# A change to a kernel

A Trainium2 kernel in raw Bass. Each change is traced through the code before it is run; then its result is given, and at the end why.

## The inputs

The reference program's inputs, by name, type and shape:

~~~text
L0_attn_x: float32 [8, 256, 256]
L0_attn_Wq: float32 [256, 2048]
L0_attn_bq: float32 [2048]
L0_attn_Wk: float32 [256, 512]
L0_attn_bk: float32 [512]
L0_attn_Wv: float32 [256, 512]
L0_attn_bv: float32 [512]
L0_attn_Wo: float32 [2048, 256]
L0_attn_bo: float32 [256]
L0_ffn_router_w: float32 [64, 256]
L0_ffn_w1: float32 [64, 96, 256]
L0_ffn_v1: float32 [64, 96, 256]
L0_ffn_w2: float32 [64, 96, 256]
~~~

## The kernel

This version passes the check below. Parts that the changes do not touch are left out, as marked.

~~~python
import concourse.bass as bass
from concourse import mybir
from contextlib import ExitStack, contextmanager
import numpy as np
B, S, D = 8, 256, 256
P = 128
T = B * S
TILES = T // P
KD = D // P
H, DH, KV = 16, 128, 4
G = H // KV
E, F, C = 64, 96, 32
EG = 4
GROUPS = E // EG
ROW = D + E
BLOCKS = 4
BT = T // BLOCKS
EPS = 1e-5
SCALE = 1.0 / float(np.sqrt(DH))
LOWEST = -3.0e38
# ... lines 21 to 34 stand in the diff
    def add(self, n=1):
        self.fixed += n
        return self.now()
    def now(self, back=0):
        value = self.fixed - back
        return value if self.turn is None else self.turn + value
@contextmanager
def turns(engine, count, rates):
    with engine.Fori(0, count) as i:
        before = [t.fixed for t, _ in rates]
# ... lines 45 to 47 left out
        for (t, per), was in zip(rates, before):
            assert t.fixed - was == per, (t.fixed - was, per)
    for t, per in rates:
        t.fixed += per * (count - 1)
        t.turn = None
def macaron_kernel(nc, x_in, wq_in, bq_in, wk_in, bk_in, wv_in, bv_in, wo_in, bo_in, router_in, up_in, down_in, out):
    f32, f32r, i32, u32 = mybir.dt.float32, mybir.dt.float32r, mybir.dt.int32, mybir.dt.uint32
    ALU, ACT, AX = mybir.AluOpType, mybir.ActivationFunctionType, mybir.AxisListType
    ds = bass.ds
    table = nc.dram_tensor("token_table", (T + 1, ROW), f32).ap()
    ctx = ExitStack()
    with ctx:
        def sem(name):
            return ctx.enter_context(nc.semaphore(name))
        def sb(stack, name, shape, dt=f32):
# ... lines 63 to 69 stand in the diff
        bk = sb(ctx, "bk", [P, KV])
        bv = sb(ctx, "bv", [P, KV])
        bo = sb(ctx, "bo", [P, KD])
        warmed = sb(ctx, "warmed", [P, 1])
        stats = sb(ctx, "stats", [P, TILES, 6])
        ln = sb(ctx, "ln", [P, 6, TILES])
        mean, rstd = ln[:, 0, :], ln[:, 1, :]
        slot_token = sb(ctx, "slot_token", [P, GROUPS])
        slot_index = sb(ctx, "slot_index", [P, GROUPS], u32)
        slot_weight = sb(ctx, "slot_weight", [P, GROUPS])
        held_token = sb(ctx, "held_token", [P, GROUPS])
        last_token = sb(ctx, "last_token", [P, 2])
        limit = sb(ctx, "limit", [1, 1], i32)
        zero_row = sb(ctx, "zero_row", [1, ROW])
        negmax, rowsum, rowinv = (sb(ctx, name, [P, 2, 4]) for name in ("negmax", "rowsum", "rowinv"))
        UP, DOWN = EG * KD * 2 * F, EG * D
        def homes(stack, name, count):
            ups, downs = sb(stack, f"up_{name}", [P, count, UP]), sb(stack, f"down_{name}", [P, count, DOWN])
            return [(ups[:, n, :].rearrange("p (j k f) -> p j k f", j=EG, k=KD), downs[:, n, :].rearrange("p (j d) -> p j d", j=EG),
                     sem(f"loaded_{name}{n}")) for n in range(count)]
        with ExitStack() as lent:
            homes_q = homes(lent, "q", 4)
        with ExitStack() as lent:
# ... lines 93 to 97 left out
            wv_raw = sb(lent, "wv_raw", [P, KD, KV * DH])
        wq = [sb(ctx, f"wq_{n}", [P, KD, H * DH], f32r) for n in ("hi", "lo")]
        wk = [sb(ctx, f"wk_{n}", [P, KD, KV * DH], f32r) for n in ("hi", "lo")]
        wv = [sb(ctx, f"wv_{n}", [P, KD, KV * DH], f32r) for n in ("hi", "lo")]
        with ExitStack() as lent:
            homes_o = homes(lent, "o", 3)
        with ExitStack() as lent:
            sb(lent, "place_of_wo_hi", [P, H, D])
            wo_raw = sb(lent, "wo_raw", [P, H, D])
        wo = [sb(ctx, f"wo_{n}", [P, H, D], f32r) for n in ("hi", "lo")]
        moe = ExitStack()
        with moe:
            homes_r = homes(moe, "r", 4)
# ... lines 111 to 118 stand in the diff
                xn = sb(router, "xn", [P, TILES, D])
                xnT = sb(router, "xnT", [P, 2, 2, KD, P])
                logitsT = sb(router, "logitsT", [E, 4 * P])
                logits = sb(router, "logits", [P, TILES, E])
                top8 = sb(router, "top8", [P, TILES, 8])
                struck = sb(router, "struck", [P, TILES, E])
                chosen = sb(router, "chosen", [P, TILES // 2, 2, E])
                expw = sb(router, "expw", [P, TILES, E])
                wsum = sb(router, "wsum", [P, 2, TILES])
                exp8 = sb(router, "exp8", [P, TILES, 8])
                key_i32 = sb(router, "key_i32", [P, T // 2], i32)
                key_of_column = sb(router, "key_of_column", [P, T // 2])
                keys = sb(router, "keys", [P, T // 2])
# ... lines 132 to 145 stand in the diff
            xn4 = sb(attention, "xn4", [P, 4, D])
            xT = [sb(attention, f"xT_{n}", [P, KD, BT], f32r) for n in ("hi", "lo")]
# ... lines 148 to 150 left out
            probs = sb(attention, "probs", [P, 2, 4, S])
            probsT = [sb(attention, f"probsT_{n}", [P, 2, 2, S], f32r) for n in ("hi", "lo")]
# ... lines 153 to 159 stand in the diff
        wk_loaded, wq_loaded, wv_loaded, wo_loaded = (sem(f"{name}_loaded") for name in ("wk", "wq", "wv", "wo"))
        weights_high = sem("weights_high")
        weights_split = sem("weights_split")
        bq_scaled = sem("bq_scaled")
        constants = sem("constants")
        key_raw = sem("key_raw")
        key_ready = sem("key_ready")
        setup_link = sem("setup_link")
# ... lines 168 to 189 left out
        gathered = [sem(f"gathered{n}") for n in range(RING)]
        slotsT_raw = sem("slotsT_raw")
        slotsT_ready = sem("slotsT_ready")
        up_done = sem("up_done")
        gate_ready = sem("gate_ready")
# ... lines 195 to 197 left out
        down_done = sem("down_done")
        weight_ready = sem("weight_ready")
        y_high = sem("y_high")
# ... lines 201 to 219 stand in the diff
        work_high = sem("work_high")
        work_taken = sem("work_taken")
# ... lines 222 to 230 left out
        y_ready = sem("y_ready")
        attention_done = sem("attention_done")
# ... lines 233 to 239 stand in the diff
            return layer_homes[layer][g]
        def loads_before(layer, g):
            place = home(layer, g)[2]
            return sum(home(l, n)[2] is place for l in range(2) for n in range(GROUPS) if (l, n) <= (layer, g))
# ... lines 244 to 250 left out
        splits += [(wq_loaded, heads_of(wq_raw, kv), [heads_of(w, kv) for w in wq], SCALE) for kv in range(1, KV)]
        splits += [(wo_loaded, rows_of(wo_raw, kv), [rows_of(w, kv) for w in wo], 1.0) for kv in range(KV)]
# ... lines 253 to 258 stand in the diff
        def fills(n, last):
            if last and n >= 12:
# ... lines 261 to 265 left out
                more += [("xT", h, 0) for h in range(KD)]
            tile = {14: 0, 15: 1, 0: 2, 16: 2, 1: 3}.get(n)
# ... lines 268 to 282 stand in the diff
            for n in range(4):
                sp.dma_start(x[:, 4 * n:4 * n + 4, :],
                             x_in[512 * n:512 * n + 512, :].rearrange("(a p) d -> p a d", p=P)).then_inc(x_loaded[n], 16)
            for dst, src in ((router_w, router_in), (bq, bq_in), (bk, bk_in), (bv, bv_in), (bo, bo_in)):
                sp.dma_start(dst[:], src).then_inc(small_loaded, 16)
            xn_seen, weights_seen, downs_seen = Tally(xn_ready), Tally(weights_ready), Tally(down_done)
            def load(layer, g):
                up_home, down_home, loaded = home(layer, g)
                sp.dma_start(up_home, up_in[g * P:g * P + P, :].rearrange("p (j k f) -> p j k f", j=EG, k=KD)).then_inc(loaded, 16)
                rows = min(P, GROUPS * F - g * F)
                sp.dma_start(down_home[0:rows], down_in[g * F:g * F + rows, :].rearrange("f (j d) -> f j d", j=EG)).then_inc(loaded, 16)
            def expert_layer(layer):
                rows = table[0:T, :].rearrange("(h p b) e -> h p b e", h=2, p=P)
                for n in range(4):
                    sp.wait_ge(xn_ready, xn_seen.add(4))
                    for half in range(2):
                        sp.dma_start(rows[half, :, 2 * n:2 * n + 2, 0:D],
                                     xn[:, 4 * n + half:4 * n + half + 3:2, :]).then_inc(table_written, 16)
                sp.wait_ge(weights_ready, weights_seen.add())
                for half in range(2):
                    sp.dma_start(rows[half, :, :, D:ROW],
                                 expw[:, half:TILES:2, :]).then_inc(table_written, 16)
                sp.wait_ge(gathered[3], 16 * (GROUPS // RING * layer + 1))
                before = downs_seen.now()
                for g in range(AHEAD, GROUPS):
                    earlier = [n for n in range(g) if home(layer, n) is home(layer, g)]
                    sp.wait_ge(down_done, before + earlier[-1] + 1)
# ... lines 310 to 314 left out
            sp.wait_ge(down_done, done_with_q)
            sp.dma_start(wk_raw[:], wk_in.rearrange("(k p) n -> p k n", p=P)).then_inc(wk_loaded, 16)
            for n in range(KD):
                sp.dma_start(wq_raw[:, n, :], wq_in[n * P:n * P + P, :]).then_inc(wq_loaded, 16)
            sp.dma_start(wv_raw[:], wv_in.rearrange("(k p) n -> p k n", p=P)).then_inc(wv_loaded, 16)
            sp.wait_ge(down_done, done_with_o)
            sp.dma_start(wo_raw[:], wo_in.rearrange("(h p) d -> p h d", p=P)).then_inc(wo_loaded, 16)
            sp.wait_ge(work_ready, len(first_fills) + len(fills(0, False)) + 1 + (BLOCKS - 1) * (WORK_PER_BLOCK - 2)
# ... lines 323 to 325 left out
            sp.wait_ge(attention_done, 1)
            for g in range(len(homes_q), AHEAD):
                load(1, g)
# ... lines 329 to 351 stand in the diff
            scales = Tally(scaled_ready)
            masks, inv, slot_seen = Tally(chosen_ready), Tally(winv_ready), Tally(slot_ready)
            written = Tally(table_written)
            moved, weighed = Tally(slotsT_raw), Tally(weight_ready)
            def expert_layer(layer):
                for half in range(2):
                    nc.gpsimd.iota(key_i32[64 * half:64 * half + 64, :], pattern=[[-1, 4], [-1024, 2], [-8, P]],
                                    base=T - 4 * half, channel_multiplier=0).then_inc(key_raw, 1)
                    pool.wait_ge(key_raw, raw.add())
                nc.gpsimd.tensor_copy(key_of_column[:], key_i32[:]).then_inc(key_ready, 1)
                pool.wait_ge(top8_ready, tops.add(4))
                nc.gpsimd.tensor_tensor(expw[:], logits[:], top8[:, :, 0:1].to_broadcast([P, TILES, E]),
# ... lines 364 to 376 left out
                for g in range(GROUPS):
                    if g >= IN_FLIGHT:
                        pool.wait_ge(slotsT_raw, moved.add())
                        pool.wait_ge(weight_ready, weighed.add())
                    nc.gpsimd.indirect_dma_start(
                        out=slots[:, g % RING, :], out_offset=None, in_=table[:, :],
                        in_offset=bass.IndirectOffsetOnAxis(ap=slot_index[:, g:g + 1], axis=0),
# ... lines 384 to 393 stand in the diff
        @block.scalar
        def _(act):
            xnT_seen, logits_seen, shift_seen = Tally(xnT_raw), Tally(logits_raw), Tally(shifted)
            logitsT_seen = Tally(logitsT_raw)
            sT_seen, up_seen, hT_seen, down_seen = Tally(slotsT_raw), Tally(up_done), Tally(hiddenT_raw), Tally(down_done)
            weight_seen = Tally(weight_ready)
            def slot_step(s, parity):
                if s + 1 < GROUPS:
                    act.wait_ge(slotsT_raw, sT_seen.add())
                    nc.scalar.copy(slotsT[:, 1 - parity, :, :].rearrange("p k t -> p (k t)"),
# ... lines 404 to 414 stand in the diff
                    nc.scalar.activation(y_parts[:, s - 1, 0, :], bank[3][:, 0:D],
                                         ACT.Identity, scale=slot_weight[:, s - 1:s]).then_inc(y_high, 1)
            def warm(function):
                nc.scalar.activation(warmed[:], bo[:, 0:1], function)
            def expert_layer(layer):
                if layer == 0:
                    warm(ACT.Exp)
                def copies(i, parity, before=True):
                    for pair in range(2):
                        act.wait_ge(xnT_raw, xnT_seen.add())
                        nc.scalar.copy(xnT[:, pair].rearrange("p t k c -> p (t k c)"), bank[pair][:]).then_inc(xnT_ready, 1)
                    if before:
                        copy_logits(i - 1)
                    act.wait_ge(logitsT_raw, logitsT_seen.add())
                    nc.scalar.copy(logitsT[:], bank[3 + parity][0:E, :]).then_inc(logitsT_ready, 1)
                def copy_logits(i):
                    act.wait_ge(logits_raw, logits_seen.add())
                    nc.scalar.copy(logits[:, 4 * i:4 * i + 4, :].rearrange("p t e -> p (t e)"),
                                   bank[2][:, 0:4 * E]).then_inc(logits_ready, 1)
# ... lines 434 to 440 left out
                warm(ACT.Silu)
                act.wait_ge(slotsT_raw, sT_seen.add())
# ... lines 443 to 459 stand in the diff
                nc.scalar.activation(hi, raw, ACT.Copy, scale=scale).then_inc(weights_high, 1)
            act.wait_ge(small_loaded, 80)
# ... lines 462 to 464 left out
            work_seen, pT_seen = Tally(work_ready), Tally(probsT_raw)
            scores_seen, max_seen, y_seen = Tally(scores_ready), Tally(negmax_ready), Tally(y_raw)
            uses = [0]
            def take_high(dst, bias=None):
# ... lines 469 to 472 left out
                if bias is None:
                    nc.scalar.copy(dst, src).then_inc(work_high, 1)
# ... lines 475 to 529 left out
        def _(dve):
            linked = Tally(link)
            def tie(ins):
                ins.then_inc(link, 1)
                dve.wait_ge(link, linked.add())
            nc.vector.sem_inc(down_free, 1)
            tie(nc.vector.memset(quadrant[:], 0.0))
            for j in range(EG):
                last = nc.vector.memset(quadrant[32 * j:32 * j + 32, j:j + 1], 1.0)
# ... lines 539 to 548 stand in the diff
                    last = nc.vector.bn_stats(stats[:, a, :], x[:, a, :])
                return last
            def moment_steps(a, b):
                even, odd = stats[:, a:b, 1], stats[:, a:b, 4]
# ... lines 553 to 558 left out
                steps = [(tt, mean_, even, odd, ALU.add),
                         (tt, var, stats[:, a:b, 2], stats[:, a:b, 5], ALU.add),
                         (tt, half_gap, even, odd, ALU.subtract),
# ... lines 562 to 578 left out
            def slot_step(layer, s, parity):
                if s < GROUPS:
                    u = s % RING
                    dve.wait_ge(gathered[u], arrived[u].add(16))
# ... lines 583 to 593 stand in the diff
                    nc.vector.scalar_tensor_tensor(
                        y_parts[:, s - 1, 1, :], bank[3][:, 0:D], slot_weight[:, s - 1:s],
                        y_parts[:, s - 1, 0, :].bitcast(f32), ALU.mult, ALU.subtract).then_inc(down_free, 1)
            def expert_layer(layer):
                for n in range(4):
# ... lines 599 to 603 left out
                    if n == 3:
                        nc.vector.tensor_tensor(exp8[:], top8[:], top8[:, :, 0:1].to_broadcast([P, TILES, 8]),
# ... lines 606 to 627 left out
                tie(nc.vector.tensor_copy(merged[:, C:2 * C], best[E:P, :]))
                for n in range(C // 8):
                    last = nc.vector.max(first_keys(n), merged[:])
                    if n < C // 8 - 1:
                        tie(last)
                        tie(nc.vector.match_replace(merged[:], first_keys(n), merged[:], -1.0))
                last.then_inc(first_ready, 1)
                dve.wait_ge(slot_raw, slot_seen.add())
                for dst in (slot_token, slot_index):
                    nc.vector.tensor_scalar(dst[:], bank[4][:, 0:GROUPS], -1.0, float(T), ALU.mult, ALU.add).then_inc(slot_ready, 1)
                dve.wait_ge(slot_ready, 2 * layer + 2)
                tie(nc.vector.scalar_tensor_tensor(held_token[:], slot_token[:], float(T), slot_token[:], ALU.is_lt, ALU.mult))
# ... lines 640 to 680 stand in the diff
                nc.vector.scalar_tensor_tensor(lo, raw, scale, hi.bitcast(f32), ALU.mult, ALU.subtract).then_inc(weights_split, 1)
            def first_keys(n):
                return slot_keys[:, 8 * n:8 * n + 8]
            for n in range(2):
                for m in range(2):
                    dve.wait_ge(x_loaded[2 * n + m], 16)
                    last = spread(range(8 * n + 4 * m, 8 * n + 4 * m + 4))
                tie(last)
# ... lines 689 to 701 stand in the diff
            between += moment_steps(4, TILES)
# ... lines 703 to 705 left out
            high_work, pT_high = Tally(work_high), Tally(probsT_high)
            scores_seen, exp_seen, y_seen = Tally(scores_ready), Tally(exp_ready), Tally(y_ready)
            uses, taken = [0], Tally(work_taken)
# ... lines 709 to 744 left out
            def output(i):
                for pair in range(2):
                    dve.wait_ge(y_ready, y_seen.add())
                    xa = x[:, i * 4 + 2 * pair:i * 4 + 2 * pair + 2, :].rearrange("p t d -> p (t d)")
                    nc.vector.tensor_tensor(xa, xa, work_ps[uses[0] % 2][:], ALU.add).then_inc(work_taken, 1)
# ... lines 750 to 797 left out
            while between:
                between.pop(0)()
# ... lines 800 to 804 left out
            moments(0, TILES - 4)
            last = output(BLOCKS - 1)
            nc.vector.sem_inc(attention_done, 1)
            tie(last)
            normalise(0, 8)
# ... lines 810 to 817 stand in the diff
            xn_seen, xnT_seen, logits_taken = Tally(xn_ready), Tally(xnT_ready), Tally(logits_ready)
            chosen_seen, keys_seen = Tally(chosen_ready), Tally(first_ready)
            arrived = [Tally(s) for s in gathered]
            sT_seen, hidden_seen, hT_seen = Tally(slotsT_ready), Tally(hidden_ready), Tally(hiddenT_ready)
            free_seen, logitsT_seen = Tally(down_free), Tally(logitsT_ready)
            def transpose_slots(s, u):
                pe.wait_ge(gathered[u], arrived[u].add(16))
                for kd in range(KD):
                    last = nc.tensor.transpose(bank[0][:, kd * P:kd * P + P],
                                               slots[:, u, kd * P:kd * P + P], ident[:])
                last.then_inc(slotsT_raw, 1)
# ... lines 829 to 839 stand in the diff
                if s + 1 < GROUPS:
                    transpose_slots(s + 1, (s + 1) % RING)
                if s >= 3:
# ... lines 843 to 849 stand in the diff
                    pe.wait_ge(loaded, 32 * loads_before(layer, s))
                    for kd in range(KD):
                        for j in range(EG):
                            last = mm(bank[1][32 * j:32 * j + 32, 0:2 * F],
                                      slotsT[:, parity, kd, 32 * j:32 * j + 32],
                                      up_home[:, j, kd, :], start=kd == 0, stop=kd == KD - 1, tile_position=(0, 32 * j))
                    last.then_inc(up_done, 1)
                if s > 0:
                    pe.wait_ge(hiddenT_ready, hT_seen.add())
                    down_home = home(layer, s - 1)[1]
# ... lines 860 to 866 stand in the diff
                def logits_of(n):
# ... lines 868 to 870 left out
                    for t in range(4):
                        last = nc.tensor.transpose(bank[2][:, t * E:t * E + E], logitsT[:, t * P:t * P + P], ident[0:E, 0:E])
                    last.then_inc(logits_raw, 1)
                    logits_taken.add()
                def transpose_tokens(u):
                    pe.wait_ge(xn_ready, xn_seen.add(2))
                    for t in range(2):
                        for kd in range(KD):
                            c = (2 * t + kd) * P
# ... lines 880 to 882 left out
                for u in range(8):
# ... lines 884 to 886 left out
                    n, pair = u // 2, u % 2
                    for kd in range(KD):
                        last = mm(bank[3 + n % 2][0:E, pair * 2 * P:(pair + 1) * 2 * P], router_w[:, kd, :],
                                  xnT[:, pair, :, kd, :], start=kd == 0, stop=kd == KD - 1)
                    if pair == 1:
# ... lines 892 to 896 left out
                for n in range(2):
                    pe.wait_ge(chosen_ready, chosen_seen.add())
                    for c in range(4):
# ... lines 900 to 905 stand in the diff
                              start=True, stop=True, tile_position=(0, 32 * j))
                last.then_inc(slot_raw, 1)
                transpose_slots(0, 0)
                for s in range(GROUPS + 1):
# ... lines 910 to 946 stand in the diff
            xn4_seen, pT_taken, probs_seen, yT_seen = Tally(xn4_ready), Tally(probsT_taken), Tally(probs_ready), Tally(yT_ready)
            exp_seen, scored, uses = Tally(exp_ready), [False], [0]
            issued = Tally(work_taken)
            last_use = {}
            def work(*needed):
                back = min([1] + [uses[0] - last_use[what] for what in needed])
                if issued.turn is not None or issued.fixed > back:
                    pe.wait_ge(work_taken, issued.now(back=back))
# ... lines 955 to 957 left out
            def three(dst, w, m, start, stop, shared=False):
                mm(dst, w[0], m[0], start=start, stop=False, skip_group_check=shared)
# ... lines 960 to 962 left out
            def split_by(count):
                if count > split_seen[0]:
                    pe.wait_ge(weights_split, count)
                    split_seen[0] = count
            def on_chip(what):
                pe.wait_ge(work_taken, issued.now(back=uses[0] - last_use[what]))
# ... lines 969 to 1049 left out
            pe.wait_ge(xn4_ready, xn4_seen.add())
            for n, job in enumerate(first_fills):
# ... lines 1052 to 1059 stand in the diff
            for n in range(1, STEPS):
                step(n, last=True)
# ... lines 1062 to 1064 left out
def kernel(L0_attn_x, L0_attn_Wq, L0_attn_bq, L0_attn_Wk, L0_attn_bk, L0_attn_Wv, L0_attn_bv, L0_attn_Wo, L0_attn_bo,
# ... lines 1066 to 1071 left out
    up = up.reshape(EG, GROUPS, 2 * F, KD, P).transpose(1, 4, 0, 3, 2).reshape(GROUPS * P, EG * KD * 2 * F)
# ... lines 1073 to 1084 left out
    result = nc.dram_tensor("out", (T, D), mybir.dt.float32, kind="ExternalOutput").ap()
# ... lines 1086 to 1088 left out
~~~

## The check

Each version is built for the chip and then run in the instruction-level simulator with its race detector on. The run must end, and the outputs must be finite and agree with the reference within bounds. A version can fail by a data race, a semaphore race, a deadlock, NaN or inf, wrong values, a read of memory that it has not written, or a refusal by the build. The simulator fills memory that was never written with NaN and refuses most reads of bytes that still belong to an earlier tile. The race detector takes semaphore waits and drains, with what follows from them, as order. Queue order serves between TensorE's matmuls and transposes, except in the row-tile case below; on another engine it does not order a compute instruction's write after an earlier compute instruction's read, whatever the distance. It also counts as data races, when nothing orders them, two engines on one PSUM bank and 32-partition quadrant, reads included; two matmuls from different row tiles of one tiling mode into one bank and quadrant; and two Pool instructions in which different Q7 cores both read or both write the same 16 partitions, the cores being counted from each operand's start partition. A wait on an engine's compute instruction covers its earlier compute instructions. Most reads of SBUF or PSUM bytes last written under another tensor's name are refused, padding included.

## Change 1, to the kernel above

~~~diff
--- before.py
+++ after.py
@@ -21,14 +21,13 @@
 ROOT_BITS = float(0x5f3759df)
 STEPS = 16
 WORK_PER_BLOCK = KV * (G + 1) + KD + STEPS + 4 + 2
-CHUNK = 256
-RING = 8
+RING = 6
 IN_FLIGHT = 5
-CHUNKS = T // CHUNK
-FIRST = 2 * CHUNK
+WIDE, NARROW = 64, 32
+RANGE = B * WIDE
+FIRST = (RANGE, RANGE + B * NARROW)
+RANGES = T // RANGE
 MARKS = 4
-PG = FIRST // CHUNK
-PARTS = GROUPS // PG
 class Tally:
     def __init__(self, sem):
         self.sem, self.fixed, self.turn = sem, 0, None
@@ -63,7 +62,7 @@
             return stack.enter_context(nc.sbuf_tensor(name, shape, dt))
         x = sb(ctx, "x", [P, TILES, D])
         ident = sb(ctx, "ident", [P, P])
-        token_of_column = sb(ctx, "token_of_column", [P, FIRST])
+        token_of_column = sb(ctx, "token_of_column", [P, FIRST[1]])
         quadrant = sb(ctx, "quadrant", [P, EG])
         router_w = sb(ctx, "router_w", [P, KD, E])
         bq = sb(ctx, "bq", [P, H])
@@ -111,8 +110,6 @@
             with ExitStack() as lent:
                 homes_s = homes(lent, "s", 1)
                 slots = sb(lent, "slots", [P, RING, ROW])
-            with ExitStack() as lent:
-                sumT = sb(lent, "sumT", [P, KD, T])
             router = ExitStack()
             with router:
                 sb(router, "place_of_home_s_", [P, UP + DOWN])
@@ -132,14 +129,17 @@
                 best = sb(router, "best", [P, C])
                 merged = sb(router, "merged", [E, 2 * C])
                 slot_keys = sb(router, "slot_keys", [E, C])
+            with ExitStack() as lent:
+                sb(lent, "place_of_home_s_and_slots_", [P, UP + DOWN + RING * ROW])
+                stage = sb(lent, "stage", [P, 3, 2 * D])
             experts = ExitStack()
             with experts:
                 sb(experts, "place_of_home_s_and_slots", [P, UP + DOWN + RING * ROW])
-                onehot = sb(experts, "onehot", [P, MARKS, FIRST], f32r)
+                onehot = sb(experts, "onehot", [P, MARKS, FIRST[1]], f32r)
                 slotsT = sb(experts, "slotsT", [P, 2, KD, P])
-                gate = sb(experts, "gate", [P, 2, F])
-                hidden = sb(experts, "hidden", [P, 2, F])
-                hiddenT = sb(experts, "hiddenT", [F, 2, P])
+                gate = sb(experts, "gate", [P, F])
+                hidden = sb(experts, "hidden", [P, F])
+                hiddenT = sb(experts, "hiddenT", [F, P])
                 weight4 = sb(experts, "weight4", [P, 2, EG])
                 y_parts = sb(experts, "y_parts", [P, GROUPS, 2, D], f32r)
         with ExitStack() as attention:
@@ -153,7 +153,10 @@
             o = [sb(attention, f"o_{n}", [P, 2, 2, S], f32r) for n in ("hi", "lo")]
             yT = sb(attention, "yT", [P, KD, BT])
         bank = [ctx.enter_context(nc.psum_tensor(f"bank{n}", [P, 512], f32)) for n in range(8)]
-        sums_ps = [[bank[4], bank[6], bank[7], bank[3]], [bank[0], bank[1], bank[2], bank[5]]]
+        def wide_sums(banks, b):
+            return banks[b // 4][WIDE * (b % 2):WIDE * (b % 2) + WIDE, D * (b // 2 % 2):D * (b // 2 % 2) + D]
+        def narrow_sums(b):
+            return bank[5][NARROW * (b % 4):NARROW * (b % 4) + NARROW, D * (b // 4):D * (b // 4) + D]
         scores_ps, probsT_ps, work_ps, out_ps = bank[0:2], bank[2:4], bank[4:6], bank[6:8]
         x_loaded = [sem(f"x_loaded{n}") for n in range(4)]
         small_loaded = sem("small_loaded")
@@ -201,19 +204,16 @@
         marked = sem("marked")
         summed = sem("summed")
         down_free = sem("down_free")
-        onehot_free = [sem(f"onehot_free{n}") for n in range(2)]
-        onehot_ready = [sem(f"onehot_ready{n}") for n in range(2)]
-        sum_free = [sem(f"sum_free{n}") for n in range(2)]
-        sum_link = [sem(f"sum_link{n}") for n in range(2)]
-        sumT_zeroed = sem("sumT_zeroed")
-        sumT_ready = sem("sumT_ready")
+        bank_summed = sem("bank_summed")
+        late_marked = [sem(f"late_marked{n}") for n in range(2)]
+        late_summed = [sem(f"late_summed{n}") for n in range(2)]
+        late_added = [sem(f"late_added{n}") for n in range(2)]
+        late_link = [sem(f"late_link{n}") for n in range(2)]
         last_token_ready = sem("last_token_ready")
         last_token_raw = sem("last_token_raw")
         limit_ready = sem("limit_ready")
-        sums_raw = sem("sums_raw")
-        late_raw = [sem(f"late_raw{n}") for n in range(2)]
-        late_final = [sem(f"late_final{n}") for n in range(2)]
         x_final = sem("x_final")
+        staged = [sem(f"staged{n}") for n in range(3)]
         out_stored = sem("out_stored")
         xn4_ready = sem("xn4_ready")
         work_ready = sem("work_ready")
@@ -233,7 +233,6 @@
         layer_homes = [homes_r + homes_q + homes_o + homes_s + homes_r,
                        homes_q + homes_r + homes_s + homes_o + homes_q]
         AHEAD = GROUPS - 4
-        done_with_s = [homes_[:AHEAD].index(homes_s[0]) + 1 for homes_ in layer_homes]
         done_with_q = layer_homes[0].index(homes_q[-1]) + 1
         done_with_o = layer_homes[0].index(homes_o[-1]) + 1
         def home(layer, g):
@@ -253,6 +252,9 @@
         Q_SPLIT, O_SPLIT = [2, 4, 5, 6], [7, 8, 9, 10]
         def place(n):
             return n // 4 % KV, n % 4 // 2, n % 2
+        def rows_of_bank(n, odd, count=4):
+            first = 4 * n + odd
+            return x[0:WIDE, 2 * first:2 * (first + count - 1):4, :]
         first_fills = [("xT", 0, 0), ("xT", 1, 0), ("k", 0, 0), ("q", 0, 0), ("q", 1, 0), ("v", 0, 0),
                        ("v", 1, 0), ("q", 2, 0), ("q", 3, 0)]
         SCORES_AT = 6
@@ -268,15 +270,6 @@
             if tile is not None:
                 more.append(("v", tile, 0))
             return more
-        def each_chunk(engine, most, run, before=None):
-            with engine.If(most >= FIRST):
-                if before:
-                    before()
-                with engine.Fori(1, CHUNKS // 2) as pair:
-                    for n in range(2):
-                        c = pair * 2 + n
-                        with engine.If(most >= c * CHUNK):
-                            run(c, bank[6 + n])
         block = ctx.enter_context(nc.Block())
         @block.sync
         def _(sp):
@@ -329,23 +322,33 @@
             expert_layer(1)
             sp.wait_ge(limit_ready, 2)
             most = nc.sync.value_load(limit[0:1, 0:1], min_val=0, max_val=T)
-            with nc.sync.If(most >= T // 2):
-                sp.wait_ge(late_final[1], B // 2)
+            with nc.sync.If(most >= FIRST[1]):
+                sp.wait_ge(late_added[1], RANGES)
             result = out.rearrange("(b h p) d -> h p b d", h=2, p=P)
             sp.dma_start(result[1], x[:, 1:TILES:2, :]).then_inc(out_stored, 16)
-            for m in range(B // 2):
-                sp.wait_ge(x_final, B // 2 + m + 1)
-                sp.dma_start(result[0, :, 2 * m:2 * m + 2, :], x[:, 4 * m:4 * m + 3:2, :]).then_inc(out_stored, 16)
-            sp.wait_ge(out_stored, 16 * (1 + B // 2))
+            rows = FIRST[1] // B
+            sp.dma_start(result[0, rows:P], x[rows:P, 0:TILES:2, :]).then_inc(out_stored, 16)
+            for n in range(2):
+                sp.wait_ge(staged[n], 1)
+                for odd in range(2):
+                    sp.dma_start(result[0, 0:WIDE, 4 * n + odd:4 * n + odd + 3:2, :],
+                                 stage[WIDE * odd:WIDE * odd + WIDE, n, :].rearrange("p (b d) -> p b d", b=2)).then_inc(out_stored, 16)
+            sp.wait_ge(staged[2], 1)
+            for j in range(4):
+                sp.dma_start(result[0, WIDE:rows, j:B:4, :],
+                             stage[NARROW * j:NARROW * j + NARROW, 2, :].rearrange("p (b d) -> p b d", b=2)).then_inc(out_stored, 16)
+            sp.wait_ge(out_stored, 16 * 10)
         @block.gpsimd
         def _(pool):
             nc.gpsimd.memset(ident[:], 0.0).then_inc(setup_link, 1)
-            nc.gpsimd.iota(key_i32[:, 0:FIRST], pattern=[[1, FIRST]], base=0, channel_multiplier=0).then_inc(setup_link, 1)
+            nc.gpsimd.iota(key_i32[:, 0:RANGE], pattern=[[1, B], [B, WIDE]], base=0, channel_multiplier=0).then_inc(setup_link, 1)
+            nc.gpsimd.iota(key_i32[:, RANGE:FIRST[1]], pattern=[[1, B], [B, NARROW]], base=RANGE,
+                           channel_multiplier=0).then_inc(setup_link, 1)
             nc.gpsimd.memset(zero_row[:], 0.0).then_inc(setup_link, 1)
-            pool.wait_ge(setup_link, 3)
+            pool.wait_ge(setup_link, 4)
             nc.gpsimd.affine_select(out=ident[:], in_=ident[:], compare_op=ALU.not_equal, fill=1.0, base=0,
                                     pattern=[[-1, P]], channel_multiplier=1).then_inc(constants, 1)
-            nc.gpsimd.tensor_copy(token_of_column[:], key_i32[:, 0:FIRST]).then_inc(constants, 1)
+            nc.gpsimd.tensor_copy(token_of_column[:], key_i32[:, 0:FIRST[1]]).then_inc(constants, 1)
             pool.wait_ge(constants, 2)
             pool.dma_start(table[T:T + 1, :], zero_row[0:1, :]).then_inc(zero_stored, 16)
             raw, tops, exp_seen = Tally(key_raw), Tally(top8_ready), Tally(exps)
@@ -384,10 +387,6 @@
                     ).then_inc(gathered[g % RING], 16)
                 moved.add(IN_FLIGHT)
                 weighed.add(IN_FLIGHT)
-                pool.wait_ge(slotsT_raw, GROUPS * (layer + 1))
-                pool.wait_ge(weight_ready, GROUPS * (layer + 1))
-                pool.wait_ge(down_done, GROUPS * layer + done_with_s[layer])
-                nc.gpsimd.memset(sumT[:, :, FIRST:T], 0.0).then_inc(sumT_zeroed, 1)
             expert_layer(0)
             pool.wait_ge(attention_done, 1)
             expert_layer(1)
@@ -404,11 +403,11 @@
                                    bank[0][:, 0:KD * P]).then_inc(slotsT_ready, 1)
                 if s > 0:
                     act.wait_ge(hiddenT_raw, hT_seen.add())
-                    nc.scalar.copy(hiddenT[:, 1 - parity, :],
+                    nc.scalar.copy(hiddenT[:],
                                    bank[2][0:F, 0:P]).then_inc(hiddenT_ready, 1)
                 if s < GROUPS:
                     act.wait_ge(up_done, up_seen.add())
-                    nc.scalar.activation(gate[:, parity, :], bank[1][:, 0:F], ACT.Silu).then_inc(gate_ready, 1)
+                    nc.scalar.activation(gate[:], bank[1][:, 0:F], ACT.Silu).then_inc(gate_ready, 1)
                 if s > 0:
                     act.wait_ge(weight_ready, weight_seen.add())
                     act.wait_ge(down_done, down_seen.add())
@@ -443,17 +442,16 @@
                 nc.scalar.copy(slotsT[:, 0, :, :].rearrange("p k t -> p (k t)"), bank[0][:, 0:KD * P]).then_inc(slotsT_ready, 1)
                 for s in range(GROUPS + 1):
                     slot_step(s, s % 2)
-                act.wait_ge(summed, GROUPS * (layer + 1))
-                nc.scalar.copy(sumT[:, 0, 0:FIRST], bank[4][:])
-                act.wait_ge(limit_ready, layer + 1)
-                act.wait_ge(sumT_zeroed, layer + 1)
-                most = nc.scalar.value_load(limit[0:1, 0:1], min_val=0, max_val=T)
-                def keep(c, sums):
-                    act.wait_ge(onehot_free[layer], (c - 1) * PARTS + MARKS)
-                    nc.scalar.copy(sumT[:, :, ds(c * CHUNK, CHUNK)],
-                                   sums[:].rearrange("p (k t) -> p k t", k=KD)).then_inc(sum_free[layer], 1)
-                each_chunk(nc.scalar, most, keep)
-                nc.scalar.drain().then_inc(sumT_ready, 1)
+                if layer == 0:
+                    act.wait_ge(bank_summed, 2)
+                    for odd in range(2):
+                        nc.scalar.copy(rows_of_bank(1, odd), bank[7][WIDE * odd:WIDE * odd + WIDE, :].rearrange(
+                            "p (b d) -> p b d", b=2)).then_inc(x_final, 1)
+                else:
+                    act.wait_ge(bank_summed, 2 + 1)
+                    nc.scalar.copy(stage[:, 0, :], bank[6][:]).then_inc(staged[0], 1)
+                    act.wait_ge(bank_summed, 2 + 3)
+                    nc.scalar.copy(stage[:, 2, :], bank[5][:]).then_inc(staged[2], 1)
             def split_high(n):
                 loaded, raw, (hi, _), scale = splits[n]
                 act.wait_ge(loaded, 16 * (KD if loaded is wq_loaded else 1))
@@ -539,10 +537,9 @@
             tie(last)
             logits_seen, key_seen, pairs_seen = Tally(logits_ready), Tally(key_ready), Tally(chosenT_raw)
             slot_seen, gates_seen = Tally(slot_raw), Tally(gate_ready)
-            high_seen, sums_seen = Tally(y_high), Tally(sums_raw)
+            high_seen = Tally(y_high)
             for layer in range(2):
-                nc.vector.sem_inc(onehot_free[layer], MARKS)
-                nc.vector.sem_inc(sum_free[layer], 2)
+                nc.vector.sem_inc(late_added[layer], 1)
             arrived = [Tally(s) for s in gathered]
             def spread(tiles):
                 for a in tiles:
@@ -583,11 +580,13 @@
                     tie(nc.vector.tensor_tensor(weight4[:, parity, :], slots[:, u, s + D:ROW:GROUPS], quadrant[:], ALU.mult))
                     nc.vector.tensor_reduce(slot_weight[:, s:s + 1], weight4[:, parity, :], AX.X, ALU.add).then_inc(weight_ready, 1)
                     if s >= MARKS:
-                        dve.wait_ge(summed, GROUPS * layer + s - MARKS + 1)
-                    nc.vector.tensor_scalar(onehot[:, s % MARKS, :], token_of_column[:], slot_token[:, s:s + 1], None,
-                                            ALU.is_equal).then_inc(marked, 1)
+                        dve.wait_ge(summed, (GROUPS - 1) * layer + s - MARKS + 1)
+                    nc.vector.tensor_scalar(onehot[:, s % MARKS, 0:FIRST[layer]], token_of_column[:, 0:FIRST[layer]],
+                                            slot_token[:, s:s + 1], None, ALU.is_equal).then_inc(marked, 1)
+                    if layer == 0 and 4 <= s < 12:
+                        spread([2 * (s - 4) + 1])
                     dve.wait_ge(gate_ready, gates_seen.add())
-                    nc.vector.tensor_tensor(hidden[:, parity, :], gate[:, parity, :], bank[1][:, F:2 * F],
+                    nc.vector.tensor_tensor(hidden[:], gate[:], bank[1][:, F:2 * F],
                                             ALU.mult).then_inc(hidden_ready, 1)
                 if s > 0:
                     dve.wait_ge(y_high, high_seen.add())
@@ -640,41 +639,49 @@
                 nc.vector.tensor_reduce(last_token[:, 0:1], held_token[:], AX.X, ALU.max).then_inc(last_token_ready, 1)
                 slot_step(layer, 0, 0)
                 dve.wait_ge(last_token_raw, layer + 1)
-                tie(nc.vector.reduce_max(last_token[0:1, 1:2], bank[6][0:1, 0:P], AX.X))
+                tie(nc.vector.reduce_max(last_token[0:1, 1:2], bank[4][0:1, P:2 * P], AX.X))
                 nc.vector.tensor_copy(limit[:], last_token[0:1, 1:2]).then_inc(limit_ready, 1)
                 for s in range(1, GROUPS + 1):
                     slot_step(layer, s, s % 2)
-                dve.wait_ge(summed, GROUPS * (layer + 1))
-                nc.vector.tensor_copy(sumT[:, 1, 0:FIRST], bank[5][:]).then_inc(sumT_ready, 1)
+                if layer == 0:
+                    dve.wait_ge(bank_summed, 1)
+                    for odd in range(2):
+                        nc.vector.tensor_copy(x[0:WIDE, 2 * odd, :], bank[6][WIDE * odd:WIDE * odd + WIDE, 0:D]).then_inc(x_final, 1)
+                else:
+                    dve.wait_ge(bank_summed, 2 + 2)
+                    nc.vector.tensor_copy(stage[:, 1, :], bank[7][:]).then_inc(staged[1], 1)
                 dve.wait_ge(limit_ready, layer + 1)
                 most = nc.vector.value_load(limit[0:1, 0:1], min_val=0, max_val=T)
-                def beyond_first():
-                    nc.vector.tensor_scalar(slot_token[:], slot_token[:], -float(FIRST), None, ALU.add).then_inc(sum_link[layer], 1)
-                def mark(c, _):
-                    dve.wait_ge(sum_link[layer], c - 1)
-                    for part in range(PARTS):
-                        dve.wait_ge(onehot_free[layer], (c - 2) * PARTS + part + 1)
-                        nc.vector.tensor_tensor(
-                            onehot[:, part % MARKS, :].rearrange("p (g t) -> p g t", g=PG),
-                            token_of_column[:, 0:CHUNK].unsqueeze(1).to_broadcast([P, PG, CHUNK]),
-                            slot_token[:, PG * part:PG * part + PG].unsqueeze(2).to_broadcast([P, PG, CHUNK]),
-                            ALU.is_equal).then_inc(onehot_ready[layer], 1)
-                    dve.wait_ge(onehot_ready[layer], (c - 1) * PARTS)
-                    nc.vector.tensor_scalar(slot_token[:], slot_token[:], -float(CHUNK), None,
-                                            ALU.add).then_inc(sum_link[layer], 1)
-                each_chunk(nc.vector, most, mark, beyond_first)
-                with nc.vector.If(most >= T // 2):
-                    for m in range(B // 2):
-                        dve.wait_ge(late_raw[layer], m + 1)
-                        add_sums(1, m).then_inc(late_final[layer], 1)
-                    dve.wait_ge(late_final[layer], B // 2)
-                    nc.vector.memset(held_token[:], 0.0)
-            def add_sums(half, m):
-                xa = x[:, 4 * m + half:4 * m + half + 3:2, :]
-                return nc.vector.tensor_tensor(xa, xa, sums_ps[half][m][:].rearrange("p (a d) -> p a d", a=2), ALU.add)
-            def add_early(m):
-                dve.wait_ge(sums_raw, sums_seen.add())
-                add_sums(0, m).then_inc(x_final, 1)
+                with nc.vector.If(most >= FIRST[layer]):
+                    dve.wait_ge(bank_summed, (2, 5)[layer])
+                    for r in range(1, RANGES):
+                        with nc.vector.If(most >= RANGE * r):
+                            late_range(layer, r)
+                    with nc.vector.If(most < RANGE * (RANGES - 1)):
+                        nc.vector.sem_inc(late_added[layer], 1)
+                    with nc.vector.If(most < RANGE * (RANGES - 2)):
+                        nc.vector.sem_inc(late_added[layer], 1)
+            def late_range(layer, r):
+                nc.vector.tensor_scalar(slot_token[:], slot_token[:], -float(RANGE), None, ALU.add).then_inc(late_link[layer], 1)
+                dve.wait_ge(late_link[layer], r)
+                before = GROUPS * (r - 1)
+                for g in range(GROUPS):
+                    if before + g >= 2:
+                        dve.wait_ge(late_summed[layer], before + g - 1)
+                    nc.vector.tensor_scalar(onehot[:, 2 + g % 2, 0:RANGE], token_of_column[:, 0:RANGE], slot_token[:, g:g + 1], None,
+                                            ALU.is_equal).then_inc(late_marked[layer], 1)
+                dve.wait_ge(late_summed[layer], before + GROUPS)
+                skip = FIRST[layer] // B - WIDE if r == 1 else 0
+                first = P // 2 * (r % 2)
+                for n in range(2):
+                    for odd in range(2):
+                        xa = x[first + skip:first + WIDE, 8 * n + 2 * odd + r // 2:8 * n + 2 * odd + r // 2 + 5:4, :]
+                        sums = bank[n][WIDE * odd + skip:WIDE * odd + WIDE, :].rearrange("p (b d) -> p b d", b=2)
+                        last = nc.vector.tensor_tensor(xa, xa, sums, ALU.add)
+                last.then_inc(late_added[layer], 1)
+                dve.wait_ge(late_added[layer], r + 1)
+                if layer == 0 and r > 1:
+                    spread(range(1, TILES, 2))
             def split_low(n):
                 _, raw, (hi, lo), scale = splits[n]
                 dve.wait_ge(weights_high, n + 1)
@@ -689,13 +696,13 @@
                 moments(8 * n, 8 * n + 8)
                 normalise(8 * n, 8 * n + 8)
             expert_layer(0)
-            spread(range(1, TILES, 2))
-            add_early(0)
-            dve.wait_ge(x_final, 1)
+            dve.wait_ge(x_final, 2)
             tie(spread((0, 2)))
             moments(0, 4)
-            between = [lambda: split_low(2)] + [lambda m=m: add_early(m) for m in range(1, 4)]
-            between.append(lambda: dve.wait_ge(x_final, 4))
+            def take_sums(odd):
+                nc.vector.tensor_copy(x[0:WIDE, 4 + 2 * odd, :], bank[6][WIDE * odd:WIDE * odd + WIDE, D:2 * D]).then_inc(x_final, 1)
+            between = [lambda: split_low(2)] + [lambda odd=odd: take_sums(odd) for odd in range(2)]
+            between.append(lambda: dve.wait_ge(x_final, 6))
             between += [lambda a=a: spread((a, a + 2)) for a in (4, 8)]
             between.append(lambda: tie(spread((12, 14))))
             between += [lambda n=n: split_low(n) for n in range(3, len(splits))]
@@ -810,8 +817,6 @@
             moments(TILES - 4, TILES)
             normalise(8, TILES)
             expert_layer(1)
-            for m in range(B // 2):
-                add_early(m)
         @block.tensor
         def _(pe):
             mm = nc.tensor.matmul
@@ -829,11 +834,36 @@
             def sum_slots(layer, s):
                 pe.wait_ge(marked, GROUPS * layer + s + 1)
                 pe.wait_ge(down_free, GROUPS * layer + s + 2)
-                for low in range(2):
-                    for kd in range(KD):
-                        last = mm(bank[4 + kd][:], y_parts[:, s, low, kd * P:kd * P + P], onehot[:, s % MARKS, :],
-                                  start=s == low == 0, stop=s == GROUPS - 1 and low == 1, skip_group_check=True)
-                last.then_inc(summed, 1)
+                final = s == GROUPS - 1
+                marks = onehot[:, s % MARKS, :]
+                for n in range(2):
+                    for low in range(2):
+                        last = sum_wide(bank[6:8], n, marks, y_parts[:, s, low, :], False, final and low == 1)
+                    if final:
+                        last.then_inc(bank_summed, 1)
+                if layer == 1:
+                    for low in range(2):
+                        for four in range(2):
+                            last = mm(bank[5][:, D * four:D * four + D], marks[:, RANGE + P * four:RANGE + P * four + P],
+                                      y_parts[:, s, low, :], start=False, stop=final and low == 1, skip_group_check=True)
+                    if final:
+                        last.then_inc(bank_summed, 1)
+                if not final:
+                    last.then_inc(summed, 1)
+            def sum_wide(banks, n, marks, parts, start, stop):
+                for pair in range(2):
+                    c = (2 * n + pair) * P
+                    last = mm(banks[n][:, D * pair:D * pair + D], marks[:, c:c + P], parts, start=start and pair == 0, stop=stop,
+                              skip_group_check=True)
+                return last
+            def take_tokens(layer):
+                for b in range(B):
+                    mm(wide_sums(bank[6:8], b), ident[:, 0:WIDE], x[:, 2 * b, :], start=b % 4 < 2, stop=False,
+                       skip_group_check=True, tile_position=(0, WIDE * (b % 2)))
+                if layer == 1:
+                    for b in range(B):
+                        mm(narrow_sums(b), ident[:, WIDE:WIDE + NARROW], x[:, 2 * b, :], start=b < 4, stop=False,
+                           skip_group_check=True, tile_position=(0, NARROW * (b % 4)))
             def slot_step(layer, s, parity):
                 if s < GROUPS:
                     pe.wait_ge(slotsT_ready, sT_seen.add())
@@ -843,7 +873,7 @@
                     sum_slots(layer, s - 3)
                 if s > 0:
                     pe.wait_ge(hidden_ready, hidden_seen.add())
-                    nc.tensor.transpose(bank[2][0:F, 0:P], hidden[:, 1 - parity, :],
+                    nc.tensor.transpose(bank[2][0:F, 0:P], hidden[:],
                                         ident[:]).then_inc(hiddenT_raw, 1)
                 if s < GROUPS:
                     up_home, _, loaded = home(layer, s)
@@ -860,7 +890,7 @@
                     pe.wait_ge(down_free, free_seen.add())
                     for j in range(EG):
                         last = mm(bank[3][32 * j:32 * j + 32, 0:D],
-                                  hiddenT[:, 1 - parity, 32 * j:32 * j + 32],
+                                  hiddenT[:, 32 * j:32 * j + 32],
                                   down_home[0:F, j, :], start=True, stop=True, tile_position=(0, 32 * j))
                     last.then_inc(down_done, 1)
             def expert_layer(layer):
@@ -900,6 +930,7 @@
                         last = nc.tensor.transpose(bank[n][:, c * P:c * P + P],
                                                    chosen[:, 4 * n + c, :, :].rearrange("p h e -> p (h e)"), ident[:])
                     last.then_inc(chosenT_raw, 1)
+                take_tokens(layer)
                 pe.wait_ge(first_ready, keys_seen.add())
                 for j in range(EG):
                     last = mm(bank[4][32 * j:32 * j + 32, 0:GROUPS], slot_keys[:], ident[0:E, GROUPS * j:GROUPS * j + GROUPS],
@@ -910,37 +941,22 @@
                     slot_step(layer, s, s % 2)
                     if s == 0:
                         pe.wait_ge(last_token_ready, layer + 1)
-                        nc.tensor.transpose(bank[6][0:1, 0:P], last_token[:, 0:1], ident[:]).then_inc(last_token_raw, 1)
+                        nc.tensor.transpose(bank[4][0:1, P:2 * P], last_token[:, 0:1], ident[:]).then_inc(last_token_raw, 1)
                 for s in range(GROUPS - 2, GROUPS):
                     sum_slots(layer, s)
                 pe.wait_ge(limit_ready, layer + 1)
                 most = nc.tensor.value_load(limit[0:1, 0:1], min_val=0, max_val=T)
-                def sum_chunk(c, sums):
-                    pe.wait_ge(sum_free[layer], c - 1)
-                    for part in range(PARTS):
-                        pe.wait_ge(onehot_ready[layer], (c - 2) * PARTS + part + 1)
-                        for g in range(PG):
-                            for low in range(2):
-                                for kd in range(KD):
-                                    last = mm(sums[:, kd * CHUNK:kd * CHUNK + CHUNK],
-                                              y_parts[:, PG * part + g, low, kd * P:kd * P + P],
-                                              onehot[:, part % MARKS, g * CHUNK:g * CHUNK + CHUNK],
-                                              start=part == g == low == kd == 0,
-                                              stop=low == 1 and PG * part + g == GROUPS - 1, skip_group_check=True)
-                        last.then_inc(onehot_free[layer], 1)
-                each_chunk(nc.tensor, most, sum_chunk)
-                pe.wait_ge(sumT_ready, 2 * (layer + 1))
-                columns = sumT[:].rearrange("p k (h s b) -> p k h b s", h=2, b=B)
-                def back(half, signal):
-                    for m in range(B // 2):
-                        for n in range(2):
-                            for kd in range(KD):
-                                c = n * D + kd * P
-                                last = nc.tensor.transpose(sums_ps[half][m][:, c:c + P], columns[:, kd, half, 2 * m + n, :], ident[:])
-                        last.then_inc(signal, 1)
-                with nc.tensor.If(most >= T // 2):
-                    back(1, late_raw[layer])
-                back(0, sums_raw)
+                with nc.tensor.If(most >= FIRST[layer]):
+                    with nc.tensor.Fori(1, RANGES) as r:
+                        with nc.tensor.If(most >= r * RANGE):
+                            pe.wait_ge(late_added[layer], r)
+                            for g in range(GROUPS):
+                                pe.wait_ge(late_marked[layer], (r - 1) * GROUPS + g + 1)
+                                for n in range(2):
+                                    for low in range(2):
+                                        last = sum_wide(bank[0:2], n, onehot[:, 2 + g % 2, :], y_parts[:, g, low, :],
+                                                        g == low == 0, g == GROUPS - 1 and low == 1)
+                                last.then_inc(late_summed[layer], 1)
             pe.wait_ge(constants, 2)
             pe.wait_ge(small_loaded, 80)
             expert_layer(0)
@@ -1052,8 +1068,8 @@
                 if n == SCORES_AT:
                     scores(0)
                 project(*job, *(["xT"] if n == KD else []))
-            pe.wait_ge(x_final, B // 2)
             step(0)
+            pe.wait_ge(x_final, 6)
             for i in range(BLOCKS - 1):
                 for n in range(1, STEPS + 1):
                     step(n)
~~~

### Trace

1. Hunks in order.
- Constants: RING 8→6, RANGE = 8·64 = 512, FIRST = (512, 768), RANGES = 4.
- token_of_column grows to 768 columns. sumT goes, stage [P,3,512] comes, onehot becomes [P,4,768], and gate, hidden and hiddenT lose their second copy.
- PSUM: wide sums in banks 6 and 7, narrow sums in bank 5, late sums in banks 0 and 1.
- Semaphores: bank_summed, late_marked, late_summed, late_added, late_link and staged are new. x_final is now incremented by two engines.
- SP: new output DMAs. Pool: second iota, sumT memset and its waits gone.
- Act, DVE, PE: new evacuation, late ranges, take_tokens, last_token transpose moved to bank 4, `x_final` wait moved behind `step(0)`.

2. Space. The experts scope peaks. Fixed tensors total 23016 B and split weights 81920, so 104936. homes_r adds 40960, giving 145896. Experts: 10240 + 7680 + 12288 + 2048 + 384 + 384 + 512 + 32 + 32768 = 66336. The total is 212232 B. The Trainium skill's SBUF page gives about 208 KiB usable, 212992 B. About 150 B of 32-byte rounding on the small tensors still fits. The router scope is 145896 + 63104 = 209000. It closes, narrowly.

3. Does RING = 6 overwrite a live slot? Gather g waits for count g−4 of slotsT_raw and weight_ready, so slots 0..g−5 are consumed; it overwrites g−6. Closed. SP's `16 * (GROUPS // RING * layer + 1)` is 48 in layer 1, already reached after layer 0's g = 3, 9, 15. The loads behind it still wait on down_done for their home, so the weak wait costs no order.

4. Single buffers. At step s PE waits hidden_ready(s−1), transposes hidden, then issues the up matmuls and up_done(s). Act writes gate after up_done(s), hence after DVE read gate(s−1). DVE writes hidden(s) after gate_ready(s), hence after the transpose. Act writes hiddenT after hiddenT_raw, which follows the previous down matmuls in PE order. All three close.

5. Column layout. The iota gives column 64b+p the value b+8p, and column 512+32b+p the value 512+b+8p. sum_wide with n, pair puts b = 4n+2·pair+odd at partition 64·odd, column 256·pair. `wide_sums(b)` agrees: b = 5 gives bank 7, partition 64, column 0. For narrow sums b = 6 gives partition 64, column 256 in both places.

6. Accumulation bits. take_tokens uses `start=b % 4 < 2`: b = 0 clears quadrants 0–1 of bank 6 and b = 1 clears quadrants 2–3; b = 2, 3 find clear bits and overwrite. The PSUM page states exactly that bank × quadrant behaviour. Bank 5 uses b < 4, one start per quadrant. Later sums use start=False. Closed.

7. Does stage overlap live onehot? Its 6144 B equal marks 0 and 1 (3072 B each). The last readers of those are s = 12, 13, ahead of bank_summed on PE. Late ranges use marks 2 and 3. Closed.

8. Late ranges. With most = 1100 in layer 1: late_added starts at 1, r=1 makes 2, r=2 makes 3, most < 1536 adds one, so 4 meets SP's wait. PE waits r = 1, 2. Skip for r=1 is 32, so x[96:128] matches bank partitions 32..63 and 96..127. For r=3, DVE's link wait covers the preceding spread reads. `summed` has 15 increments per layer, matching `(GROUPS - 1) * layer`.

9. Output DMAs: 1 + 1 + 4 + 4 = 10, as waited. bank_summed: 2 in layer 0, 3 in layer 1; the waits 3, 4, 5 name banks 6, 7, 5.

10. x_final in layer 0. DVE does `dve.wait_ge(bank_summed, 1)`, then two `tensor_copy` into `x[0:WIDE, 2 * odd, :]`, each `.then_inc(x_final, 1)`. Act does `act.wait_ge(bank_summed, 2)`, then two copies of bank 7 into rows_of_bank(1, odd) (tiles 8, 12 and 10, 14), also `.then_inc(x_final, 1)`. After expert_layer(0) DVE runs `dve.wait_ge(x_final, 2)` and `tie(spread((0, 2)))`, which reads tiles 0 and 2. Are the first two increments necessarily DVE's own? Act's copies wait only on PE's second bank_summed, not on DVE's copies. The value 2 can be two from Act, one from each, or two from DVE.

11. Does anything between the DVE copies and that wait close it? What stands there is `dve.wait_ge(limit_ready, layer + 1)`, met long before at slot 0, a value_load, and the If. Without most ≥ 512 the branch has no effect. Even the bank_summed wait inside it is PE's and says nothing about DVE's copies. No drain stands there. The VectorE page warns that its pipeline drain does not make a same-engine read after write safe, so the semaphore is needed for tiles 0 and 2. The old code incremented x_final from DVE alone, so the ambiguity is new. The later waits for 6 need all six increments and are sound.

12. PE's `x_final` ≥ 6 now follows step(0), whose body is left out; whether it touches banks 6 or 7 cannot be read. DVE still supplies the remaining two increments from `between`, behind only split_low(2), and no cycle shows in the printed lines.

13. Forecast. Layout, buffers, counts and space close. The fault left is the wait on x_final ≥ 2, which increments of two unordered engines can meet. That structure holds on every run with `most` below 512 in layer 0. The detector should name a semaphore race; the unordered read of tiles 0 and 2 is its companion, as a data race.

Verdict before the run: it fails with a semaphore race (chance of passing: 8 in 100).

### Result

The version failed with a semaphore race.

~~~text
SemaphoreRace: DVE (I-2461) waits for semaphore $181 x_final >= 2, which can be met by DVE (I-2287) (incremented it to 1), DVE (I-2288) (incremented it to 2) and also by Activation (I-575) (incremented it to 3), Activation (I-576) (incremented it to 4): on hardware the wait may pass after either.
~~~

## Trying a fix

Step 10 found this fault: DVE I-2461 is its `dve.wait_ge(x_final, 2)`, I-2287 and I-2288 its two copies, and Activation I-575 and I-576 the bank 7 copies. A repair must order Activation's increments behind DVE's; Activation's own wait for 2 keeps all six counts.

~~~diff
--- before.py
+++ after.py
@@ -445,4 +445,5 @@
                 if layer == 0:
                     act.wait_ge(bank_summed, 2)
+                    act.wait_ge(x_final, 2)
                     for odd in range(2):
                         nc.scalar.copy(rows_of_bank(1, odd), bank[7][WIDE * odd:WIDE * odd + WIDE, :].rearrange(
~~~

Before Activation's copies only DVE can raise x_final, so 2 now means both DVE copies; the later increments follow the two counted ones. The total stays six. No cycle appears: DVE's copies need only PE's first bank_summed, and Activation has finished its slot steps by then. The remaining risk is a second fault hidden behind this one, likeliest around step(0), whose body is left out, or in the late ranges and output DMAs. Chance of passing: 77 in 100.

The patched version passed the check.

The run confirms that, with Activation's wait in place, no semaphore race remains in the check; it was not run on a chip. The patch cures the fault by fixing which increments 2 means. It gives up the overlap of Activation's bank 7 copies with DVE's first two. "must order Activation's increments behind DVE's" is too strong: by the rule below, ordering them after DVE's wait for 2 would also serve, and so would a separate semaphore for Activation's two increments, with the waits for 6 adjusted.

## Why change 1 failed

An increment that a wait did not count is safe if ordered after the wait or after the increments it counted; Activation's two were ordered after neither. Before the change DVE's `add_early` alone raised `x_final`.

On hardware the guarantee would be lost too, but harm to values is unclear and not run: the VectorE page denies that a pipeline drain secures a read after write, yet measured that one intervening DVE operation removed the stale read. Tile 2's copy follows tile 0's; tile 0's `bn_stats` precedes tile 2's.

The trace in hindsight. The forecast was right. Steps 10 and 11 decided it. Step 11 misses one order: with `most` at least 512, `dve.wait_ge(late_link[layer], r)` in `late_range` waits on a later DVE instruction and so covers both copies before the wait for 2. Then neither the semaphore ambiguity nor its companion data race on tiles 0 and 2 stands, since DVE already knows both of its own increments at the wait for 2. The run did not report that data race; in the patched version the wait for 2 needs both DVE copies. The pass also shows that the tensors fit, as step 2 forecast, and settles for the simulator the doubt in step 12, which rested on the left-out body of `step`.

To carry over. When a change adds an increment to an existing semaphore, check every wait below the full total: is each increment that it does not count ordered after the wait, or after the increments that it counts? Here 6 of 6 left none uncounted, while 2 of 6 could be met by either engine.
